# A change to a kernel

A Trainium2 kernel in raw Bass. Each change is traced through the code before it is run; then its result is given, and at the end why.

## The inputs

The reference program's inputs, by name, type and shape:

~~~text
x: float32 [4, 128, 128, 128]
L0_conv_ln0_g: float32 [128]
L0_conv_ln0_b: float32 [128]
L0_conv_ln1_g: float32 [128]
L0_conv_ln1_b: float32 [128]
L0_conv_ln2_g: float32 [128]
L0_conv_ln2_b: float32 [128]
L0_conv_W_out: float32 [128, 128]
L0_conv_W_whiten: float32 [128, 128]
L0_conv_W_key: float32 [512, 128]
L0_conv_W_recep: float32 [128, 128]
L0_conv_W_value: float32 [128, 512]
L0_ffn_router_w: float32 [128, 8]
L0_ffn_router_b: float32 [8]
L0_ffn_expert_w: float32 [8, 128, 128]
L0_ffn_expert_b: float32 [8, 128]
~~~

## The kernel

This version passes the check below. Parts that the changes do not touch are left out, as marked.

~~~python
from contextlib import ExitStack
import concourse.bass as bass
from concourse import mybir
P = 128
TILES = 4
TOKENS = TILES * P
SLOTS = 2
UNROLL = 4
ACT = mybir.ActivationFunctionType
ALU = mybir.AluOpType
F32 = mybir.dt.float32
F32R = mybir.dt.float32r
U32 = mybir.dt.uint32
EPS_CHANNEL = 1e-6
EPS = 1e-5
DEPTH = 7
FIRST_LOOPED = 9
X, T0, T1, X1 = range(4)
Z2_TURN = 0
SCALAR_TILE = 1
BLOCK = 32
PAIRS = 3
TANH_BLOCK = 1
ATT_FIRST = (2, 3)
SUM_ORDER = (0, 2, 1, 3)
def metaformer_layer(
    nc: bass.Bass,
    x: bass.AP,
    ln0_g: bass.AP,
    ln0_b: bass.AP,
    ln1_g: bass.AP,
    ln1_b: bass.AP,
    ln2_g: bass.AP,
    ln2_b: bass.AP,
    w_out_t: bass.AP,
# ... lines 36 to 45 left out
):
    B, C, H, W = x.shape
    HID = w_key_t.shape[1]
    HB = HID // P
    E = router_w.shape[1]
    HALF = E // 2
    PER_IMAGE = H * W // TOKENS
    GROUPS = B * PER_IMAGE
    CHUNKS = 2 * TILES
    VECTOR_TILES = [t for t in range(TILES) if t != SCALAR_TILE]
    VECTORS = TILES - 1
    QUADS = P // BLOCK
    assert C == P and H * W % TOKENS == 0 and HALF * P == TOKENS and HB == 4 and E == 8
    ROUNDS = (GROUPS - 3 - FIRST_LOOPED) // UNROLL
    last_looped = FIRST_LOOPED + ROUNDS * UNROLL
    swapped = {GROUPS - 3: GROUPS - 2, GROUPS - 2: GROUPS - 3}
    x_groups = x.rearrange("b c h w -> b c (h w)").rearrange("b c (n t) -> c b n t", t=TOKENS)
    out_groups = out.rearrange("b c h w -> b c (h w)").rearrange("b c (n t) -> c b n t", t=TOKENS)
    with ExitStack() as ctx:
        def sb(name, shape, dt=F32):
            return ctx.enter_context(nc.sbuf_tensor(name, shape, dt))
        def sem(name):
            return ctx.enter_context(nc.semaphore(name))
        psum = ctx.enter_context(nc.psum_tensor("psum", [P, 8 * TOKENS], F32))
        bank = [psum[:, i * TOKENS:(i + 1) * TOKENS] for i in range(8)]
        turn_a, att, value, turn_b = bank[0], bank[1], bank[5], bank[7]
        hidden = [bank[3], bank[4], bank[5], bank[6]]
        expert_means, rout_means = (bank[2], bank[6]), bank[1][:, 0:router_w.shape[1]]
        expert_pairs = [psum[:, i * TOKENS:(i + 2) * TOKENS] for i in (3, 5, 1)]
        def tiled(t):
            return t[:].rearrange("p (t c) -> p t c", t=TILES)
        ident = sb("ident", [P, P])
        over_c = sb("over_c", [P, P])
        less_over_c = sb("less_over_c", [P, P])
        minus_half = sb("minus_half", [P, 3, TILES])
        eps_rows = sb("eps_rows", [P, 4, TILES])
        expert_ids = sb("expert_ids", [P, TILES * 2, E])
# ... lines 83 to 112 left out
        z1 = sb("z1", [P, TILES, C])
# ... lines 114 to 123 left out
        x1 = sb("x1", [P, UNROLL, TILES, C])
# ... lines 125 to 136 left out
        weighted = sb("weighted", [P, UNROLL, E, TOKENS])
        paced = sb("paced", [P, 3, UNROLL])
# ... lines 139 to 149 left out
        y_stored = [sem(f"y_stored{i}") for i in range(SLOTS)]
        z1_turned, z2_turned, z3_turned = (sem(n) for n in ("z1_turned", "z2_turned", "z3_turned"))
        att_done, recep_done, value_done, router_done = (
            sem(n) for n in ("att_done", "recep_done", "value_done", "router_done"))
        last_y_turned, last_y_ready, last_y_stored = sem("last_y_turned"), sem("last_y_ready"), sem("last_y_stored")
        key_done = sem("key_done")
        experts_done = sem("experts_done")
        x_tok_ready, z1_ready, silu_ready, z2_ready, z2_hi_ready = (
            sem(n) for n in ("x_tok_ready", "z1_ready", "silu_ready", "z2_ready", "z2_hi_ready"))
        z2_full_ready, z3_full_ready = sem("z2_full_ready"), sem("z3_full_ready")
        relu_ready, squared_ready = sem("relu_ready"), sem("squared_ready")
        gate_ready, z3_ready, z3_hi_ready, gap_tanh_ready, y_ready = (
            sem(n) for n in ("gate_ready", "z3_ready", "z3_hi_ready", "gap_tanh_ready", "y_ready"))
        weighted_scalar_ready = sem("weighted_scalar_ready")
        bn_ready, var_eps_ready = sem("bn_ready"), sem("var_eps_ready")
        bn_x1_ready, var_x1_ready = sem("bn_x1_ready"), sem("var_x1_ready")
        centred_ready, t0_ready, t1_ready, z2_lo_ready = (
            sem(n) for n in ("centred_ready", "t0_ready", "t1_ready", "z2_lo_ready"))
        gated_kv_ready, x1_ready, z3_lo_ready = (sem(n) for n in ("gated_kv_ready", "x1_ready", "z3_lo_ready"))
        logits_ready = sem("logits_ready")
        top_logit_ready, top_index_ready, logit_gap_ready, top_prob_ready, one_hot_ready, one_hot_weighted, gates_ready = (
            sem(n) for n in ("top_logit_ready", "top_index_ready", "logit_gap_ready", "top_prob_ready",
                             "one_hot_ready", "one_hot_weighted", "gates_ready"))
        weighted_ready = sem("weighted_ready")
        rstd_t_ready, shift_t_ready = sem("rstd_t_ready"), sem("shift_t_ready")
        rstd_x1_ready, shift_x1_ready = sem("rstd_x1_ready"), sem("shift_x1_ready")
        carried_ready = sem("carried_ready")
        halves_added, quarters_added, experts_added = (
            sem(n) for n in ("halves_added", "quarters_added", "experts_added"))
        y_sum_ready = sem("y_sum_ready")
        def y_group(place):
            return swapped.get(place, place) if isinstance(place, int) else place
        def direct(g):
            return isinstance(g, int) and g >= GROUPS - 2
        def count(g, per=1, extra=0):
            return (g + 1) * per + extra
        def live(g):
            return 0 <= g < GROUPS if isinstance(g, int) else True
        def wait_for(eng, semaphore, g, per=1, extra=0):
            if live(g):
                eng.wait_ge(semaphore, count(g, per, extra))
        def wait_first(eng, *choices):
            for semaphore, g, per, extra in choices:
                if live(g):
                    eng.wait_ge(semaphore, count(g, per, extra))
                    return
        def wait_weighted(eng, g, t):
            if t == SCALAR_TILE:
                eng.wait_ge(weighted_scalar_ready, count(g))
            else:
                eng.wait_ge(weighted_ready, count(g - 1, VECTORS, VECTOR_TILES.index(t) + 1))
        def quad(t, i):
            return t[i * BLOCK:(i + 1) * BLOCK, :].rearrange("r (j n) -> r j n", j=QUADS)
        def quad_of(groups, g, i):
            image = groups[:, g // PER_IMAGE, g % PER_IMAGE, :]
            return image[:, i * P:(i + 1) * P].rearrange("(j r) n -> r j n", r=BLOCK)
        def block_order(t):
            return t.rearrange("p (j t a) -> p t j a", j=QUADS, t=TILES)
        def tokens_of(t, j):
            return t[:].rearrange("c (t j r) -> c j t r", t=TILES, j=QUADS)[:, j]
        def lasts(place):
            return sum(direct(y_group(i)) for i in range(place + 1))
        def y_count(place):
            return place + 1 - lasts(place) if isinstance(place, int) else count(place)
        def statistics_rows(s):
            rows = [row for row, g in ((X, s + 1), (T0, s), (T1, s - 1)) if live(g)]
            return (rows[0], rows[-1] + 1) if rows else None
        def run_steps(eng, step, prepare={}):
            for s in range(FIRST_LOOPED):
                if s in prepare:
                    prepare[s]()
                step(s, s % UNROLL)
            with nc.Fori(0, ROUNDS, engines=(eng.engine,), hint_back_edge=True, head_slot={eng.engine: 0}) as turn:
                for i in range(UNROLL):
                    step(turn * UNROLL + FIRST_LOOPED + i, (FIRST_LOOPED + i) % UNROLL)
            for s in range(last_looped, GROUPS + DEPTH):
                step(s, s % UNROLL)
        block = ctx.enter_context(nc.Block())
        @block.sync
        def _(sp):
            def load_x(g, k):
                wait_for(sp, x_tok_ready, g - 2)
                for i in range(QUADS):
                    sp.dma_start(quad(x_in[:, k, :], i), quad_of(x_groups, g, i)).then_inc(x_loaded[k], 16)
            load_x(0, 0)
            sp.dma_start(ident[:], identity).then_inc(ident_loaded, 16)
            load_x(1, 1)
            def step(s, q):
                k = q % SLOTS
                if live(s + 3):
                    load_x(s + 3, 1 - k)
                place = s - 7
                if live(place):
                    g = y_group(place)
                    if direct(g):
                        sp.wait_ge(last_y_ready, lasts(place))
                        sp.dma_start(out_groups[:, g // PER_IMAGE, g % PER_IMAGE, :], y_out[:, 1 - k, :]).then_inc(last_y_stored, 16)
                    else:
                        sp.wait_ge(y_ready, y_count(place))
                        for i in range(QUADS):
                            sp.dma_start(quad_of(out_groups, g, i), quad(y_out[:, 1 - k, :], i)).then_inc(y_stored[1 - k], 16)
            load_x(2, 0)
            run_steps(sp, step)
            for k in range(SLOTS):
                sp.wait_ge(y_stored[k], 64 * ((GROUPS + 1 - k) // 2 - (2 if k == (GROUPS - 1) % SLOTS else 0)))
            sp.wait_ge(last_y_stored, 32)
        @block.tensor
        def _(pe):
            def split_product(dst, lhs_hi, lhs_lo, rhs_hi, rhs_lo):
                pe.matmul(dst, lhs_hi, rhs_hi, start=True, stop=False)
                pe.matmul(dst, lhs_hi, rhs_lo, start=False, stop=False)
                return pe.matmul(dst, lhs_lo, rhs_hi, start=False, stop=True)
            def keep_busy(n):
                pe.wait_ge(fills_ready, 1)
                for _ in range(n):
                    pe.matmul(bank[2][:, 0:P], over_c[:], less_over_c[:], start=True, stop=True)
            def merge_mix():
                keep_busy(24)
                pe.wait_ge(mix_loaded, 16 * MIX_LOADS)
                pe.wait_ge(fills_ready, 1)
                pe.matmul(bank[3][:], whiten[:], keyrecep[:, 0:HID], start=True, stop=True)
                pe.matmul(bank[4][:, 0:C], whiten[:], keyrecep[:, HID:], start=True, stop=True).then_inc(merged_done, 1)
                keep_busy(14)
            def prepare_means():
                pe.wait_ge(scaled_ready, 1)
                pe.matmul(bank[5][:], over_c[:], scaled[:, 0:HID], start=True, stop=True)
                pe.matmul(bank[0][:, 0:C], over_c[:], scaled[:, HID:], start=True, stop=True).then_inc(mix_means_done, 1)
                pe.wait_ge(experts_loaded, 16 * EXPERT_LOADS)
                for h, means in enumerate(expert_means):
                    part = slice(h * TOKENS, (h + 1) * TOKENS)
                    pe.matmul(means[:], less_over_c[:], raw_exp[:, part], start=True, stop=False)
                    pe.matmul(means[:], over_c[0:1, :], exp_bias[:, part], start=False, stop=True)
                pe.wait_ge(t1_ready, 1)
                pe.matmul(rout_means, less_over_c[:], raw_rout[:], start=True, stop=False)
                pe.matmul(rout_means, over_c[0:1, :], rout_bias[:], start=False, stop=True).then_inc(expert_means_done, 1)
                pe.wait_ge(full_ready, 1)
            def turn(dst, src_tile, done):
                for i in range(TILES):
                    last = pe.transpose(dst[:, i * P:(i + 1) * P], src_tile(i), ident[:])
                last.then_inc(done, 1)
            def turn_sum(dst, g, done):
                slot = g % UNROLL
                for n, i in enumerate(SUM_ORDER):
                    wait_weighted(pe, g, i)
                    tok = slice(i * P, (i + 1) * P)
                    for e in range(E + 1):
                        last = pe.matmul(dst[:, tok], weighted[:, slot, e, tok] if e < E else x1[:, slot, i, :], ident[:],
                                         is_transpose=True, start=(e == 0 and n == 0), stop=(e == E), skip_group_check=True)
                last.then_inc(done, 1)
            def step(s, q):
                k = q % SLOTS
                g = s - 4
                if live(g):
                    wait_for(pe, z3_ready, g)
                    wait_for(pe, silu_ready, s - 2)
                    turn(turn_b, lambda t: z3[:, t, :], z3_turned)
                g = s - 3
                if live(g):
                    wait_for(pe, squared_ready, g, HB)
                    if live(s - 5):
                        wait_weighted(pe, s - 5, SCALAR_TILE)
                for t in range(TILES):
                    g = s - 3
                    if live(g):
                        for j in range(HB):
                            last = pe.matmul(value[:, t * C:(t + 1) * C], squared[:, j, t * P:(t + 1) * P], wvalue[:, j, :],
                                             start=(j == 0), stop=(j == HB - 1))
                        if t == TILES - 1:
                            last.then_inc(value_done, 1)
                    g = s - 2
                    if t == Z2_TURN and live(g):
                        wait_for(pe, z2_ready, g)
                        wait_for(pe, gate_ready, s - 3)
                        turn(turn_a, lambda t: z2[:, t, :], z2_turned)
                if isinstance(s, int) and s - 5 in (GROUPS - 2, GROUPS - 1):
                    turn_sum((turn_a, turn_b)[s - 3 - GROUPS], s - 5, last_y_turned)
                g = s - 1
                if live(g):
                    wait_for(pe, z1_ready, g)
                    wait_first(pe, (z3_lo_ready, s - 4, 1, 0), (silu_ready, s - 2, 1, 0))
                    turn(turn_b, lambda t: z1[:, t, :], z1_turned)
                g = s - 4
                if live(g):
                    wait_for(pe, z3_full_ready, g)
                    if live(s - 5):
                        wait_weighted(pe, s - 5, 3)
                    else:
                        wait_for(pe, relu_ready, s - 3, HB)
                    for j in range(QUADS):
                        last = pe.matmul(hidden[1][j * BLOCK:(j + 1) * BLOCK, 0:P], full_rout[:], tokens_of(z3_full, j),
                                         start=True, stop=True, tile_position=(0, j * BLOCK))
                    last.then_inc(router_done, 1)
                def multiply_key():
                    wait_for(pe, z2_lo_ready, s - 2)
                    if isinstance(s, int) and s == 2:
                        pe.wait_ge(weights_split, 1)
                        pe.wait_ge(full_ready, 3)
                    for j in range(HB):
                        g = s - 2
                        if live(g):
                            if j == 1:
                                wait_first(pe, (logits_ready, s - 4, 1, 0), (relu_ready, s - 3, HB, 0))
                            elif live(s - 5):
                                wait_weighted(pe, s - 5, 3 if j == 0 else 1)
                            else:
                                wait_for(pe, relu_ready, s - 3, HB)
                            if j == 2:
                                wait_for(pe, gated_kv_ready, s - 3)
                            cut = slice(j * P, (j + 1) * P)
                            split_product(hidden[j][:], mix_hi[:, cut], mix_lo[:, cut], z2_hi[:], z2_lo[:]).then_inc(key_done, 1)
                def multiply_att():
                    g = s - 1
                    if live(g):
                        wait_for(pe, silu_ready, g)
                        if isinstance(g, int) and g == 0:
                            pe.wait_ge(rows_doubled, 1)
# ... lines 366 to 371 left out
                        for t in range(TILES):
                            last = pe.matmul(att[:, t * C:(t + 1) * C], silu[:, t * P:(t + 1) * P], wout[:], start=True, stop=True)
                        last.then_inc(att_done, 1)
                if isinstance(s, int) and s in ATT_FIRST:
                    multiply_att()
# ... lines 377 to 381 left out
                if live(g):
                    wait_for(pe, z2_full_ready, g)
                    for t in range(TILES):
                        tok = slice(t * P, (t + 1) * P)
                        last = pe.matmul(turn_a[:, t * C:(t + 1) * C], z2_full[:, tok], full[:, HID:], start=True, stop=True)
                    last.then_inc(recep_done, 1)
                g = s - 4
                if live(g):
                    wait_for(pe, z3_lo_ready, g)
                    if isinstance(g, int) and g == 0:
                        pe.wait_ge(weights_split, 2)
# ... lines 393 to 416 left out
        def _(act):
            def load(dst, source, loaded):
                act.dma_start(dst, source).then_inc(loaded, 16)
            def normalise(dst, src, row, ready):
                for t in range(TILES):
                    last = act.activation(dst[:, t, :], src[:, t, :], ACT.Identity,
                                          bias=shift[:, row, t:t + 1], scale=rstd[:, row, t:t + 1])
                last.then_inc(ready, 1)
            def step(s, q):
                k = q % SLOTS
                g = s - 4
                if live(g):
                    wait_for(act, z3_turned, g)
                    wait_for(act, experts_done, g - 1, CHUNKS)
                    act.activation(z3_hi[:], turn_b[:], ACT.Identity, bias=1.0).then_inc(z3_hi_ready, 1)
                    wait_for(act, router_done, g - 1)
                    act.activation(z3_full[:], turn_b[:], ACT.Identity, bias=1.0).then_inc(z3_full_ready, 1)
                def split_z2():
                    g = s - 2
                    if live(g):
                        wait_for(act, z2_turned, g)
                        wait_for(act, recep_done, g - 1)
                        act.activation(z2_hi[:], turn_a[:], ACT.Identity, bias=1.0).then_inc(z2_hi_ready, 1)
                def normalise_z1():
                    g = s - 1
                    if live(g):
                        act.wait_ge(shift_t_ready, count(g))
                        wait_for(act, z1_turned, g - 1)
                        normalise(z1, t0[:, 1 - k], T0, z1_ready)
                if isinstance(s, int) and s == 2:
# ... lines 447 to 451 left out
                def copy_z2():
                    g = s - 2
                    if live(g):
                        wait_for(act, z2_lo_ready, g)
                        act.activation(z2_full[:], turn_a[:], ACT.Identity, bias=1.0).then_inc(z2_full_ready, 1)
                def make_silu():
                    g = s - 1
                    if live(g):
                        wait_for(act, z1_turned, g)
                        wait_for(act, att_done, g - 1)
                        act.activation(silu[:], turn_b[:], ACT.Silu, bias=b1_col, scale=g1_col).then_inc(silu_ready, 1)
                if isinstance(s, int) and s == 2:
                    make_silu()
# ... lines 465 to 468 left out
                for j in range(HB + 1):
# ... lines 470 to 477 left out
                            act.wait_ge(relu_ready, count(g - 1, HB, j))
                            act.activation(squared[:, j - 1, :], relu[:, j - 1, :], ACT.Square).then_inc(squared_ready, 1)
                    g = s - 4
                    if j == TANH_BLOCK and live(g):
                        wait_for(act, logit_gap_ready, g)
                        act.activation(gap_tanh[:], logit_gap[:], ACT.Tanh, scale=0.5).then_inc(gap_tanh_ready, 1)
                g = s - 2
                if live(g):
                    wait_for(act, recep_done, g)
                    wait_for(act, gated_kv_ready, g - 1)
                    act.activation(gate_tanh[:], turn_a[:], ACT.Tanh, scale=0.5).then_inc(gate_ready, 1)
                place = s - 7
                if live(place) and direct(y_group(place)):
                    act.wait_ge(last_y_turned, lasts(place))
                    if lasts(place) == 1:
                        act.wait_ge(y_stored[1 - k], load_count(place - 2, 1 - k))
                    else:
                        act.wait_ge(last_y_stored, 16)
                    act.activation(y_out[:, 1 - k, :].rearrange("c (i t a) -> c t i a", i=QUADS, t=TILES),
                                   (turn_a, turn_b)[lasts(place) - 1].rearrange("c (t i a) -> c t i a", i=QUADS, t=TILES), ACT.Copy).then_inc(last_y_ready, 1)
                g = s - 3
                if live(g):
                    act.wait_ge(shift_x1_ready, count(g))
                    wait_for(act, z3_turned, g - 1)
                    normalise(z3, x1[:, (q - 3) % UNROLL], X1, z3_ready)
                g = s - 4
                if live(g):
                    wait_for(act, gates_ready, g)
                    wait_for(act, y_ready, g - UNROLL)
                    t = SCALAR_TILE
                    act.wait_ge(experts_done, count(g - 1, CHUNKS, 2 * t + 2))
                    for e in range(E):
                        last = act.activation(weighted[:, q, e, t * C:(t + 1) * C], expert_pairs[t % PAIRS][:, e * C:(e + 1) * C], ACT.Copy,
                                              scale=gates[:, t, e:e + 1])
                    last.then_inc(weighted_scalar_ready, 1)
                g = s - 1
                if live(g):
# ... lines 515 to 535 left out
        def _(dve):
            def prepare_rows():
                dve.wait_ge(rows_loaded, 16 * ROW_LOADS)
                dve.tensor_scalar(g0_row[:], g0_row[:], 2.0 * (1.0 + EPS) ** -0.5, None, ALU.mult)
                dve.tensor_scalar(b0_row[:], b0_row[:], 2.0, None, ALU.mult)
                dve.tensor_scalar(wout[:], wout[:], 2.0, None, ALU.mult).then_inc(rows_doubled, 1)
                dve.wait_ge(rows_doubled, 1)
            def prepare_mix():
                dve.wait_ge(mix_loaded, 16 * MIX_LOADS)
                dve.tensor_tensor(b2_less_g2, b2_col, g2_col, ALU.subtract).then_inc(b2_less_g2_ready, 1)
                dve.wait_ge(merged_done, 1)
                dve.tensor_copy(merged[:, 0:HID], bank[3][:])
                dve.tensor_copy(merged[:, HID:], bank[4][:, 0:C]).then_inc(merged_ready, 1)
                dve.wait_ge(b2_less_g2_ready, 1)
                dve.wait_ge(merged_ready, 1)
                dve.tensor_scalar(scaled[:], merged[:], b2_less_g2, None, ALU.mult).then_inc(scaled_ready, 1)
            def finish_mix():
                dve.wait_ge(mix_means_done, 1)
                dve.scalar_tensor_tensor(full[:, 0:HID], merged[:, 0:HID], g2_col, bank[5][:], ALU.mult, ALU.add)
                dve.scalar_tensor_tensor(full[:, HID:HID + C], merged[:, HID:], g2_col, bank[0][:, 0:C], ALU.mult, ALU.add
                                         ).then_inc(full_ready, 1)
                dve.wait_ge(full_ready, 1)
                dve.tensor_copy(mix_hi[:], full[:, 0:HID]).then_inc(weights_hi_ready, 1)
                dve.wait_ge(weights_hi_ready, 1)
                dve.tensor_tensor(mix_lo[:], full[:, 0:HID], mix_hi[:].bitcast(F32), ALU.subtract).then_inc(weights_split, 1)
            def finish_experts():
                dve.wait_ge(expert_means_done, 1)
                dve.tensor_tensor(full_rout[:, 0:E], rout_means, raw_rout[:], ALU.add).then_inc(full_ready, 1)
                for h, means in enumerate(expert_means):
                    part = slice(h * TOKENS, (h + 1) * TOKENS)
                    last = dve.tensor_tensor(full_exp[:, part], means[:], raw_exp[:, part], ALU.add)
                last.then_inc(full_ready, 1)
            def split_experts():
                dve.wait_ge(full_ready, 3)
                dve.tensor_copy(exp_hi[:], full_exp[:]).then_inc(weights_hi_ready, 1)
                dve.wait_ge(weights_hi_ready, 2)
                dve.tensor_tensor(exp_lo[:], full_exp[:], exp_hi[:].bitcast(F32), ALU.subtract).then_inc(weights_split, 1)
            def pair_statistics(src, row, pairs=range(TILES // 2)):
                for i in pairs:
                    last = dve.bn_stats(bn[:, row, i, :], src[:, 2 * i:2 * i + 2, :].rearrange("p j c -> p c j"))
                return last
            moments = bn[:].rearrange("p r i (j f) -> p r (i j) f", j=2)
            def moments_to_rows(rows, done):
                dve.tensor_scalar(neg_mean[:, rows], moments[:, rows, :, 1], -1.0, None, ALU.mult)
                dve.scalar_tensor_tensor(var_eps[:, rows], moments[:, rows, :, 2], 1.0 / C, eps_rows[:, rows], ALU.mult, ALU.add
                                         ).then_inc(done, 1)
            def turn_x(g, q, k):
                dve.wait_ge(x_loaded[k], load_count(g, k))
                wait_for(dve, carried_ready, g - UNROLL, 16)
                dve.transpose(x_tok[:, q].rearrange("p t (j r) -> p t j r", r=BLOCK), block_order(x_in[:, k, :])).then_inc(x_tok_ready, 1)
            def make_centred(g, q):
                dve.wait_ge(rstd_t_ready, count(g))
                for t in range(TILES):
                    last = dve.scalar_tensor_tensor(centred[:, t, :], x_tok[:, q, t, :], neg_mean[:, X, t:t + 1], g0_row[:],
                                                    ALU.add, ALU.mult)
                last.then_inc(centred_ready, 1)
            def prepare_first():
                turn_x(0, 0, 0)
                dve.wait_ge(x_tok_ready, 1)
                pair_statistics(x_tok[:, 0], X).then_inc(bn_ready, 1)
                dve.wait_ge(constants_ready, 1)
                dve.wait_ge(bn_ready, 1)
                moments_to_rows(slice(X, X + 1), var_eps_ready)
                prepare_rows()
                make_centred(0, 0)
                turn_x(1, 1, 1)
                dve.wait_ge(x_tok_ready, 2)
                pair_statistics(x_tok[:, 1], X)
            def step(s, q):
                k = q % SLOTS
                def make_t0():
                    if live(s):
                        dve.wait_ge(centred_ready, count(s))
                        for t in range(TILES):
                            last = dve.scalar_tensor_tensor(t0[:, k, t, :], centred[:, t, :], rstd[:, X, t:t + 1], b0_row[:],
                                                            ALU.mult, ALU.add)
                        last.then_inc(t0_ready, 1)
                if not isinstance(s, int) or s != 2:
                    make_t0()
                if live(s - 4):
                    wait_for(dve, z3_hi_ready, s - 4)
                    wait_for(dve, z3_full_ready, s - 4)
                    dve.scalar_tensor_tensor(z3_lo[:], turn_b[:], 1.0, z3_hi[:].bitcast(F32), ALU.add, ALU.subtract
                                             ).then_inc(z3_lo_ready, 1)
                if live(s - 2):
                    wait_for(dve, z2_hi_ready, s - 2)
                    dve.scalar_tensor_tensor(z2_lo[:], turn_a[:], 1.0, z2_hi[:].bitcast(F32), ALU.add, ALU.subtract
                                             ).then_inc(z2_lo_ready, 1)
                if isinstance(s, int) and s == 2:
                    finish_experts()
                    make_t0()
                if live(s - 3):
                    wait_for(dve, value_done, s - 3)
                    if not live(s - 2):
                        wait_for(dve, gate_ready, s - 3)
                    dve.scalar_tensor_tensor(gated_kv[:], gate_tanh[:], 1.0, value[:], ALU.add, ALU.mult
                                             ).then_inc(gated_kv_ready, 1)
                if live(s - 4):
                    wait_for(dve, router_done, s - 4)
                    dve.transpose(logits[:].rearrange("p t e -> p (t e)"), hidden[1][:, 0:P]).then_inc(logits_ready, 1)
                if live(s - 3):
                    dve.wait_ge(gated_kv_ready, count(s - 3))
                    wait_for(dve, carried_ready, s - 3, 16)
                    wait_for(dve, y_sum_ready, s - 7, 16)
                    dve.tensor_tensor(x1[:, (q - 3) % UNROLL], tiled(gated_kv), t1[:, (q - 3) % UNROLL], ALU.add).then_inc(x1_ready, 1)
                wait_for(dve, logits_ready, s - 4)
                if live(s):
                    dve.wait_ge(t0_ready, count(s))
                    last_bn = pair_statistics(t0[:, k], T0)
                if live(s - 4):
                    for t in range(TILES):
                        last = dve.max(top_logit[:, t, :], logits[:, t, 0:E])
                    last.then_inc(top_logit_ready, 1)
                if live(s - 3):
                    dve.wait_ge(x1_ready, count(s - 3))
# ... lines 651 to 654 left out
                if live(s - 3):
                    pair_statistics(x1[:, (q - 3) % UNROLL], X1, range(1, TILES // 2)).then_inc(bn_x1_ready, 1)
                if live(s - 4):
                    for t in range(TILES):
                        last = dve.max_index(top_index[:, t, :], top_logit[:, t, :], logits[:, t, 0:E])
                    last.then_inc(top_index_ready, 1)
                if live(s - 3):
                    dve.wait_ge(bn_x1_ready, count(s - 3))
                    wait_for(dve, shift_x1_ready, s - 4)
                    moments_to_rows(slice(X1, X1 + 1), var_x1_ready)
                if live(s - 4):
# ... lines 666 to 668 left out
                    wait_for(dve, gap_tanh_ready, s - 4)
                    dve.tensor_scalar(top_prob[:], gap_tanh[:], 0.5, 0.5, ALU.mult, ALU.add).then_inc(top_prob_ready, 1)
                if live(s - 1):
                    wait_for(dve, att_done, s - 1)
                    dve.tensor_tensor(t1[:, (q - 1) % UNROLL], tiled(att), t0[:, 1 - k], ALU.add).then_inc(t1_ready, 1)
                if live(s - 4):
                    dve.wait_ge(top_prob_ready, count(s - 4))
# ... lines 676 to 684 left out
                if live(s - 4):
                    dve.wait_ge(one_hot_weighted, count(s - 4))
                    dve.tensor_tensor(gates[:], one_hot[:, :, 0, :], one_hot[:, :, 1, :], ALU.add).then_inc(gates_ready, 1)
                if rows:
                    dve.wait_ge(bn_ready, count(s + 1))
                    if not isinstance(s, int) or s > 0:
                        dve.wait_ge(shift_t_ready, count(s - 1))
                    moments_to_rows(slice(*rows), var_eps_ready)
                if isinstance(s, int) and s == 1:
                    finish_mix()
                def weigh(t):
                    dve.wait_ge(experts_done, count(s - 5, CHUNKS, 2 * t + 2))
                    dve.tensor_tensor(weighted[:, q, :, t * C:(t + 1) * C], expert_pairs[t % PAIRS].rearrange("p (e c) -> p e c", e=E),
                                      gates[:, t, :].unsqueeze(2).to_broadcast([P, E, C]), ALU.mult).then_inc(weighted_ready, 1)
                place = s - 7
                if live(place) and not direct(y_group(place)):
                    g = y_group(place)
                    slot = g % UNROLL if isinstance(g, int) else (q - 7) % UNROLL
                    wait_for(dve, y_sum_ready, g, 16)
                    if live(place - 2):
                        dve.wait_ge(y_stored[1 - k], load_count(place - 2, 1 - k))
                    dve.transpose(block_order(y_out[:, 1 - k, :]), weighted[:, slot, 0].rearrange("p (t j r) -> p t j r", t=TILES, r=BLOCK)
                                  ).then_inc(y_ready, 1)
                if live(s - 4):
                    dve.wait_ge(gates_ready, count(s - 4))
                    weigh(0)
                if live(s + 2):
                    turn_x(s + 2, (q + 2) % UNROLL, k)
                    dve.wait_ge(x_tok_ready, count(s + 2))
                    pair_statistics(x_tok[:, (q + 2) % UNROLL], X)
                if live(s - 4):
                    weigh(2)
                    weigh(3)
                if live(s + 1):
                    make_centred(s + 1, (q + 1) % UNROLL)
            run_steps(dve, step, {0: prepare_first, 1: prepare_mix, 4: split_experts})
        @block.gpsimd
        def _(pool):
            pool.memset(over_c[:], 1.0 / C)
            pool.memset(less_over_c[:], -1.0 / C).then_inc(fills_ready, 1)
            for e in range(E):
                pool.memset(expert_ids[:, :, e:e + 1], float(e))
            for row, eps in ((X, EPS * EPS_CHANNEL / (1.0 + EPS)), (T1, 4 * EPS), (T0, 4 * EPS), (X1, EPS)):
                pool.memset(eps_rows[:, row, :], eps)
            pool.memset(full_rout[:], 0.0)
            pool.memset(minus_half[:], -0.5).then_inc(constants_ready, 1)
            pool.wait_ge(constants_ready, 1)
            def step(s, q):
                k = q % SLOTS
                def add_halves(slot, n, done):
                    pool.dma_start(weighted[:, slot, 0:n].rearrange("p e t -> p (e t)"),
                                   weighted[:, slot, n:2 * n].rearrange("p e t -> p (e t)"), accum_op=ALU.add).then_inc(done, 16)
                def add_tokens(dst, src, done):
                    pool.dma_start(dst, src, accum_op=ALU.add).then_inc(done, 16)
                if live(s - 5) and not direct(s - 5):
                    wait_weighted(pool, s - 5, SCALAR_TILE)
                    wait_weighted(pool, s - 5, TILES - 1)
                    pool.tensor_tensor(paced[:, 0, q:q + 1], minus_half[:, 0, 0:1], minus_half[:, 0, 0:1], ALU.add)
                    add_halves((q - 5) % UNROLL, 4, halves_added)
                if live(s - 2):
                    wait_for(pool, z2_ready, s - 2)
                    if live(s + 1):
                        wait_for(pool, x_tok_ready, s + 1)
                    else:
                        wait_for(pool, carried_ready, s - 3, 16)
                if not direct(s - 6):
                    wait_for(pool, quarters_added, s - 6, 16)
                if live(s - 2) or live(s - 6):
                    pool.tensor_tensor(paced[:, 1, q:q + 1], minus_half[:, 0, 0:1], minus_half[:, 0, 0:1], ALU.add)
                if live(s - 2):
                    slot = (q - 2) % UNROLL
                    add_tokens(t1[:, slot].rearrange("p t c -> p (t c)"), x_tok[:, slot].rearrange("p t c -> p (t c)"), carried_ready)
                if live(s - 6) and not direct(s - 6):
                    add_halves((q - 6) % UNROLL, 1, experts_added)
                if live(s - 3):
                    wait_for(pool, var_x1_ready, s - 3)
                    wait_for(pool, z3_ready, s - 4)
                    pool.tensor_tensor(rstd[:, X1], var_eps[:, X1], minus_half[:, 0], ALU.pow).then_inc(rstd_x1_ready, 1)
                    wait_for(pool, rstd_x1_ready, s - 3)
                    pool.tensor_tensor(shift[:, X1], neg_mean[:, X1], rstd[:, X1], ALU.mult).then_inc(shift_x1_ready, 1)
                if statistics_rows(s):
                    pool.wait_ge(var_eps_ready, count(s + 1))
                if live(s) or live(s - 1):
                    lo, hi = (X if live(s + 1) else T0 if live(s) else T1), (T1 if live(s - 1) else T0) + 1
                    wait_for(pool, z1_ready, s - 1)
                    wait_for(pool, z2_ready, s - 2)
                    wait_for(pool, t0_ready, s)
                    pool.tensor_tensor(rstd[:, lo:hi], var_eps[:, lo:hi], minus_half[:, 0:hi - lo], ALU.pow).then_inc(rstd_t_ready, 1)
                    rows = slice(max(lo, T0), hi)
                    pool.wait_ge(rstd_t_ready, count(s + 1))
                    pool.tensor_tensor(shift[:, rows], neg_mean[:, rows], rstd[:, rows], ALU.mult).then_inc(shift_t_ready, 1)
                if live(s - 6) and not direct(s - 6):
                    wait_for(pool, experts_added, s - 6, 16)
                    wait_for(pool, y_sum_ready, s - 7, 16)
                if not direct(s - 5):
                    wait_for(pool, halves_added, s - 5, 16)
                if live(s - 5) or live(s - 6):
                    pool.tensor_tensor(paced[:, 2, q:q + 1], minus_half[:, 0, 0:1], minus_half[:, 0, 0:1], ALU.add)
                if live(s - 6) and not direct(s - 6):
                    slot = (q - 6) % UNROLL
                    add_tokens(weighted[:, slot, 0], x1[:, slot].rearrange("p t c -> p (t c)"), y_sum_ready)
                if live(s - 5) and not direct(s - 5):
                    add_halves((q - 5) % UNROLL, 2, quarters_added)
            pool.wait_ge(var_eps_ready, 1)
            pool.tensor_tensor(rstd[:, X], var_eps[:, X], minus_half[:, 0], ALU.pow).then_inc(rstd_t_ready, 1)
            run_steps(pool, step)
ROW_LOADS, MIX_LOADS, EXPERT_LOADS = 3, 7, 5
def load_count(g, k):
    return (g // 2 + 1) * 64 if isinstance(g, int) else (g - k + 2) * 32
def kernel(**inputs):
    import numpy as np
    import concourse.bacc as bacc
    from concourse.bass_utils import run_bass_kernel_spmd
    p = "L0_conv_"
# ... lines 799 to 814 left out
    args = [nc.dram_tensor(n, a.shape, mybir.dt.from_np(a.dtype), kind="ExternalInput").ap() for n, a in arrays.items()]
    args.append(nc.dram_tensor("out", arrays["in_x"].shape, F32, kind="ExternalOutput").ap())
# ... lines 817 to 820 left out
~~~

## The check

Each version is built for the chip and then run in the instruction-level simulator with its race detector on. The run must end, and the outputs must be finite and agree with the reference within bounds. A version can fail by a data race, a semaphore race, a deadlock, NaN or inf, wrong values, a read of memory that it has not written, or a refusal by the build. The simulator fills memory that was never written with NaN and refuses most reads of bytes that still belong to an earlier tile.

## Change 1, to the kernel above

~~~diff
--- before.py
+++ after.py
@@ -20,6 +20,7 @@
 SCALAR_TILE = 1
 BLOCK = 32
 PAIRS = 3
+PAIRED_TILES = (0, 2)
 TANH_BLOCK = 1
 ATT_FIRST = (2, 3)
 SUM_ORDER = (0, 2, 1, 3)
@@ -58,7 +59,6 @@
     assert C == P and H * W % TOKENS == 0 and HALF * P == TOKENS and HB == 4 and E == 8
     ROUNDS = (GROUPS - 3 - FIRST_LOOPED) // UNROLL
     last_looped = FIRST_LOOPED + ROUNDS * UNROLL
-    swapped = {GROUPS - 3: GROUPS - 2, GROUPS - 2: GROUPS - 3}
     x_groups = x.rearrange("b c h w -> b c (h w)").rearrange("b c (n t) -> c b n t", t=TOKENS)
     out_groups = out.rearrange("b c h w -> b c (h w)").rearrange("b c (n t) -> c b n t", t=TOKENS)
     with ExitStack() as ctx:
@@ -176,9 +176,11 @@
         carried_ready = sem("carried_ready")
         halves_added, quarters_added, experts_added = (
             sem(n) for n in ("halves_added", "quarters_added", "experts_added"))
-        y_sum_ready = sem("y_sum_ready")
-        def y_group(place):
-            return swapped.get(place, place) if isinstance(place, int) else place
+        y_sum_ready, paired_ready = sem("y_sum_ready"), sem("paired_ready")
+        def halved(g):
+            return isinstance(g, int) and g == GROUPS - 3
+        def paired_count(g, t):
+            return t + 1 if halved(g) else TILES + (g - GROUPS + 2) * len(PAIRED_TILES) + PAIRED_TILES.index(t) + 1
         def direct(g):
             return isinstance(g, int) and g >= GROUPS - 2
         def count(g, per=1, extra=0):
@@ -208,7 +210,7 @@
         def tokens_of(t, j):
             return t[:].rearrange("c (t j r) -> c j t r", t=TILES, j=QUADS)[:, j]
         def lasts(place):
-            return sum(direct(y_group(i)) for i in range(place + 1))
+            return sum(direct(i) for i in range(place + 1))
         def y_count(place):
             return place + 1 - lasts(place) if isinstance(place, int) else count(place)
         def statistics_rows(s):
@@ -240,7 +242,7 @@
                     load_x(s + 3, 1 - k)
                 place = s - 7
                 if live(place):
-                    g = y_group(place)
+                    g = place
                     if direct(g):
                         sp.wait_ge(last_y_ready, lasts(place))
                         sp.dma_start(out_groups[:, g // PER_IMAGE, g % PER_IMAGE, :], y_out[:, 1 - k, :]).then_inc(last_y_stored, 16)
@@ -251,7 +253,7 @@
             load_x(2, 0)
             run_steps(sp, step)
             for k in range(SLOTS):
-                sp.wait_ge(y_stored[k], 64 * ((GROUPS + 1 - k) // 2 - (2 if k == (GROUPS - 1) % SLOTS else 0)))
+                sp.wait_ge(y_stored[k], 64 * ((GROUPS + 1 - k) // 2 - 1))
             sp.wait_ge(last_y_stored, 32)
         @block.tensor
         def _(pe):
@@ -290,11 +292,15 @@
             def turn_sum(dst, g, done):
                 slot = g % UNROLL
                 for n, i in enumerate(SUM_ORDER):
+                    terms = E
                     wait_weighted(pe, g, i)
+                    if i in PAIRED_TILES:
+                        terms = E // 2
+                        pe.wait_ge(paired_ready, paired_count(g, i))
                     tok = slice(i * P, (i + 1) * P)
-                    for e in range(E + 1):
-                        last = pe.matmul(dst[:, tok], weighted[:, slot, e, tok] if e < E else x1[:, slot, i, :], ident[:],
-                                         is_transpose=True, start=(e == 0 and n == 0), stop=(e == E), skip_group_check=True)
+                    for e in range(terms + 1):
+                        last = pe.matmul(dst[:, tok], weighted[:, slot, e, tok] if e < terms else x1[:, slot, i, :], ident[:],
+                                         is_transpose=True, start=(e == 0 and n == 0), stop=(e == terms), skip_group_check=True)
                 last.then_inc(done, 1)
             def step(s, q):
                 k = q % SLOTS
@@ -323,11 +329,6 @@
                         turn(turn_a, lambda t: z2[:, t, :], z2_turned)
                 if isinstance(s, int) and s - 5 in (GROUPS - 2, GROUPS - 1):
                     turn_sum((turn_a, turn_b)[s - 3 - GROUPS], s - 5, last_y_turned)
-                g = s - 1
-                if live(g):
-                    wait_for(pe, z1_ready, g)
-                    wait_first(pe, (z3_lo_ready, s - 4, 1, 0), (silu_ready, s - 2, 1, 0))
-                    turn(turn_b, lambda t: z1[:, t, :], z1_turned)
                 g = s - 4
                 if live(g):
                     wait_for(pe, z3_full_ready, g)
@@ -339,6 +340,11 @@
                         last = pe.matmul(hidden[1][j * BLOCK:(j + 1) * BLOCK, 0:P], full_rout[:], tokens_of(z3_full, j),
                                          start=True, stop=True, tile_position=(0, j * BLOCK))
                     last.then_inc(router_done, 1)
+                g = s - 1
+                if live(g):
+                    wait_for(pe, z1_ready, g)
+                    wait_first(pe, (z3_lo_ready, s - 4, 1, 0), (silu_ready, s - 2, 1, 0))
+                    turn(turn_b, lambda t: z1[:, t, :], z1_turned)
                 def multiply_key():
                     wait_for(pe, z2_lo_ready, s - 2)
                     if isinstance(s, int) and s == 2:
@@ -487,12 +493,9 @@
                     wait_for(act, gated_kv_ready, g - 1)
                     act.activation(gate_tanh[:], turn_a[:], ACT.Tanh, scale=0.5).then_inc(gate_ready, 1)
                 place = s - 7
-                if live(place) and direct(y_group(place)):
+                if live(place) and direct(place):
                     act.wait_ge(last_y_turned, lasts(place))
-                    if lasts(place) == 1:
-                        act.wait_ge(y_stored[1 - k], load_count(place - 2, 1 - k))
-                    else:
-                        act.wait_ge(last_y_stored, 16)
+                    act.wait_ge(y_stored[1 - k], load_count(place - 2, 1 - k))
                     act.activation(y_out[:, 1 - k, :].rearrange("c (i t a) -> c t i a", i=QUADS, t=TILES),
                                    (turn_a, turn_b)[lasts(place) - 1].rearrange("c (t i a) -> c t i a", i=QUADS, t=TILES), ACT.Copy).then_inc(last_y_ready, 1)
                 g = s - 3
@@ -617,6 +620,13 @@
                     wait_for(dve, z3_full_ready, s - 4)
                     dve.scalar_tensor_tensor(z3_lo[:], turn_b[:], 1.0, z3_hi[:].bitcast(F32), ALU.add, ALU.subtract
                                              ).then_inc(z3_lo_ready, 1)
+                def add_halves_of(g, t):
+                    wait_weighted(dve, g, t)
+                    low, high = (weighted[:, g % UNROLL, e:e + E // 2, t * C:(t + 1) * C] for e in (0, E // 2))
+                    dve.tensor_tensor(low, low, high, ALU.add).then_inc(paired_ready, 1)
+                if halved(s - 5):
+                    for t in range(1, TILES):
+                        add_halves_of(s - 5, t)
                 if live(s - 2):
                     wait_for(dve, z2_hi_ready, s - 2)
                     dve.scalar_tensor_tensor(z2_lo[:], turn_a[:], 1.0, z2_hi[:].bitcast(F32), ALU.add, ALU.subtract
@@ -697,8 +707,8 @@
                     dve.tensor_tensor(weighted[:, q, :, t * C:(t + 1) * C], expert_pairs[t % PAIRS].rearrange("p (e c) -> p e c", e=E),
                                       gates[:, t, :].unsqueeze(2).to_broadcast([P, E, C]), ALU.mult).then_inc(weighted_ready, 1)
                 place = s - 7
-                if live(place) and not direct(y_group(place)):
-                    g = y_group(place)
+                if live(place) and not direct(place):
+                    g = place
                     slot = g % UNROLL if isinstance(g, int) else (q - 7) % UNROLL
                     wait_for(dve, y_sum_ready, g, 16)
                     if live(place - 2):
@@ -708,12 +718,16 @@
                 if live(s - 4):
                     dve.wait_ge(gates_ready, count(s - 4))
                     weigh(0)
+                    if halved(s - 4) or direct(s - 4):
+                        add_halves_of(s - 4, 0)
                 if live(s + 2):
                     turn_x(s + 2, (q + 2) % UNROLL, k)
                     dve.wait_ge(x_tok_ready, count(s + 2))
                     pair_statistics(x_tok[:, (q + 2) % UNROLL], X)
                 if live(s - 4):
                     weigh(2)
+                    if direct(s - 4):
+                        add_halves_of(s - 4, 2)
                     weigh(3)
                 if live(s + 1):
                     make_centred(s + 1, (q + 1) % UNROLL)
@@ -736,7 +750,12 @@
                                    weighted[:, slot, n:2 * n].rearrange("p e t -> p (e t)"), accum_op=ALU.add).then_inc(done, 16)
                 def add_tokens(dst, src, done):
                     pool.dma_start(dst, src, accum_op=ALU.add).then_inc(done, 16)
-                if live(s - 5) and not direct(s - 5):
+                if halved(s - 5):
+                    pool.wait_ge(paired_ready, TILES)
+                    wait_for(pool, quarters_added, s - 6, 16)
+                    pool.tensor_tensor(paced[:, 0, q:q + 1], minus_half[:, 0, 0:1], minus_half[:, 0, 0:1], ALU.add)
+                    add_halves((q - 5) % UNROLL, 2, quarters_added)
+                elif live(s - 5) and not direct(s - 5):
                     wait_weighted(pool, s - 5, SCALAR_TILE)
                     wait_weighted(pool, s - 5, TILES - 1)
                     pool.tensor_tensor(paced[:, 0, q:q + 1], minus_half[:, 0, 0:1], minus_half[:, 0, 0:1], ALU.add)
@@ -776,14 +795,14 @@
                 if live(s - 6) and not direct(s - 6):
                     wait_for(pool, experts_added, s - 6, 16)
                     wait_for(pool, y_sum_ready, s - 7, 16)
-                if not direct(s - 5):
+                if not direct(s - 5) and not halved(s - 5):
                     wait_for(pool, halves_added, s - 5, 16)
                 if live(s - 5) or live(s - 6):
                     pool.tensor_tensor(paced[:, 2, q:q + 1], minus_half[:, 0, 0:1], minus_half[:, 0, 0:1], ALU.add)
                 if live(s - 6) and not direct(s - 6):
                     slot = (q - 6) % UNROLL
                     add_tokens(weighted[:, slot, 0], x1[:, slot].rearrange("p t c -> p (t c)"), y_sum_ready)
-                if live(s - 5) and not direct(s - 5):
+                if live(s - 5) and not direct(s - 5) and not halved(s - 5):
                     add_halves((q - 5) % UNROLL, 2, quarters_added)
             pool.wait_ge(var_eps_ready, 1)
             pool.tensor_tensor(rstd[:, X], var_eps[:, X], minus_half[:, 0], ALU.pow).then_inc(rstd_t_ready, 1)
~~~

### Trace

1. The diff in order.
   - New constant `PAIRED_TILES = (0, 2)`; `swapped` and `y_group` go.
   - New semaphore `paired_ready`, helpers `halved`, `paired_count`; `lasts` counts `direct(i)`.
   - SP: the place is the group; the last `y_stored` wait uses `- 1` for both slots.
   - PE: `turn_sum` takes 4 experts plus x1 on tiles 0 and 2 after a `paired_ready` wait; the z1 turn (bank 7) moves behind the router product (bank 4).
   - ACT: both direct copies wait on `y_stored[1 - k]`.
   - DVE: `add_halves_of` added at three places, in place on `weighted`; places unswapped.
   - Pool: group GROUPS-3 skips the 4-expert DMA and starts with its 2-expert DMA.
   Write N for GROUPS.

2. Are the new branches reached only with integers? `last_looped = FIRST_LOOPED + ROUNDS * UNROLL` is at most N-3, so the hardware loop ends at s = N-4 or earlier. The branches fire at s = N+1 (`halved(s-4)`), N+2, N+3 and N+4 (the `PAIRED_TILES` branch of `turn_sum`), all unrolled. In the loop, `halved` and `direct` return False through `isinstance`. The slot `g % UNROLL` equals the q written by `weigh`, because g = s-4. This closes.

3. Values of `paired_ready`, all incremented by DVE:
   - s = N+1: tile 0 of N-3 gives 1.
   - s = N+2: tiles 1, 2, 3 of N-3 give 4, then N-2 tile 0 gives 5 and tile 2 gives 6.
   - s = N+3: N-1 gives 7 and 8.
   `paired_count(N-2, 0)` is 4+0+0+1 = 5, tile 2 is 6; N-1 gives 7 and 8. Pool's wait for `TILES` is 4. One strict-FIFO engine makes all increments, so no value can be reached by a different set of them.

4. Does `add_halves_of` read its input too early? `wait_weighted(dve, g, t)` precedes it. For tile 0 it asks 3g+1, for 2 it asks 3g+2, for 3 it asks 3g+3; these are the counts of the matching `weigh` calls. Tile 1 waits `weighted_scalar_ready` at g+1, written by ACT's last copy. The same-engine read-after-write, which the Trainium skill says DRAIN does not make safe, thus has a semaphore. Both operands are SBUF F32 [128, 4, 128] views starting at partition 0, so the different-quadrant hazard is absent. The output coincides exactly with the first input. The generator is unpacked at once, giving experts 0:4 and 4:8.

5. Are the sums right? For N-3, all four tiles fold 8 experts to 4. Pool then runs `add_halves(slot, 2, quarters_added)`, adding 2:4 to 0:2; at s = N+3 it adds 1:2 to 0:1, then x1. That totals eight experts. For N-2 and N-1, tiles 0 and 2 fold to 4 and PE sums 4 plus x1; tiles 1 and 3 keep 8 terms. `start` is still true only on the first matmul into the bank, and `stop=(e == terms)` moves to the new last one. Later tiles use disjoint columns whose bits were cleared by that start, so each first write overwrites. Values agree.

6. Can the Pool DMA race? At s = N+2 Pool waits for `paired_ready` 4, which covers every DVE write of N-3, and DVE tile 1 had waited for ACT. It also waits `quarters_added` for N-4, (N-3)*16, before adding another 16, so the two DMAs do not share the counter in flight. The repeated wait for N-4 further down is already met. At s = N+3 the wait for N-3 is (N-2)*16, the total from all of groups 0..N-3. The experts DMA of N-4 uses another slot. The experts DMA of N-3 follows that quarters wait.

7. Does the missing `halves_added` increment for N-3 starve a wait? The wait is skipped by `not halved(s - 5)` at N+2, and later `direct(s - 5)` holds, also for N and above. Nobody else printed waits on it. This closes.

8. Deadlock through the new DVE waits at N+2: tile 1 needs ACT's copy of N-3 at ACT step N+1. That needs gates (DVE step N+1), `experts_done` (PE step N+1) and `y_ready` of N-7 (DVE step N). ACT's earlier z3 normalise needs `shift_x1_ready` for N-2, from Pool step N+1. Pool step N+2 waits for DVE's tiles 1 to 3, which come before any DVE wait on Pool step N+2's results. Nothing points backwards.

9. The moved z1 turn. Does anything the router needs depend on the turn of the same step? Router waits `z3_full_ready` (first in ACT's step, behind earlier router and expert work) and `wait_weighted(pe, s - 5, 3)`, from DVE step s-1; at s = 4 it waits `relu_ready` of group 1, whose products were issued in step 3. None uses `z1_turned` of step s. The turn keeps its own waits: `z3_lo_ready(s-4)`, and DVE issues z3_lo after `z3_hi_ready` and `z3_full_ready`, so every bank 7 reader is done. The router writes bank 4 guarded by its unchanged wait, and `multiply_key` j = 1 still waits `logits_ready`. att still follows the turn. Parts of ACT's step and `multiply_att` are left out; the printed dependencies show no cycle.

10. PSUM for the final sums. PE writes turn_a at s = N+3; turn_a's last reader is gate_tanh of N-1 at ACT step N+1. In SUM_ORDER the first guard is tile 0 of N-2, whose DVE step is N+2. Does that cover ACT's read? Not by itself on name alone: but DVE at step N+2 waits, for `gated_kv` with `not live(s - 2)`, on `gate_ready` of N-1 before `weigh(0)`. That orders ACT's read; DVE's own z2_lo is earlier still. turn_b at N+4: tile 0 of N-1 comes after z3_lo of N-1, which waited for z3_hi and z3_full. Both are ordered.

11. Output places. Place N-3 (s = N+4) transposes group N-3 after `y_sum_ready` (N-2)*16 from Pool step N+3. Place N-2 (s = N+5) has lasts 1 and reads turn_a; place N-1 (s = N+6) has lasts 2 and reads turn_b. ACT waits for `y_stored` of place-2: groups N-4 and N-3, both non-direct, same parity, so `load_count` equals the slot's full total. The two direct places now use opposite slots, so dropping the `last_y_stored` 16 wait leaves no reuse unguarded. SP's `y_count(N-3)` is N-2, the number of DVE transposes. The end waits are slot total minus one group each, plus 32 for the two direct stores. Consistent.

12. Slot reuse of `weighted`: N-1's slot previously held N-5, read by DVE at step N+2 before `weigh` at N+3, and ACT still waits `y_ready` at N-4 counts. No group follows that would overwrite the folded slots.

13. Forecast: no fault was found. The riskiest new access is Pool's early accumulate DMA on group N-3's slot, closed by `pool.wait_ge(paired_ready, TILES)` together with `wait_for(pool, quarters_added, s - 6, 16)`. The residual risk lies in left-out ACT lines. A pass is expected.

Verdict before the run: it passes the check (chance of passing: 87 in 100).

### Result

The version passed the check. It also gave the right result on a Trainium2 chip.

## Why change 1 passed

A near version failed with a semaphore race:

~~~text
SemaphoreRace: Pool (I-5301) waits for semaphore $173 quarters_added >= 2000, which can be met by Pool (I-5296) (incremented it to 2000) and also by Pool (I-5299) (incremented it to 2016): on hardware the wait may pass after either.
~~~

From that version to this one:

~~~diff
--- before.py
+++ after.py
@@ -753,4 +753,5 @@
                 if halved(s - 5):
                     pool.wait_ge(paired_ready, TILES)
+                    wait_for(pool, quarters_added, s - 6, 16)
                     pool.tensor_tensor(paced[:, 0, q:q + 1], minus_half[:, 0, 0:1], minus_half[:, 0, 0:1], ALU.add)
                     add_halves((q - 5) % UNROLL, 2, quarters_added)
~~~

The risk is the early `add_halves((q - 5) % UNROLL, 2, quarters_added)` for group GROUPS-3. In the original order each `quarters_added` DMA was issued at the end of a step, after that step's `wait_for(pool, quarters_added, s - 6, 16)`, so only one increment was ever outstanding at that wait. The `halved(s - 5)` branch issues the DMA at the head of step GROUPS+2, before that wait.

The near version had no wait on `quarters_added` in front of it, only the one on `paired_ready`. Its later wait asks for `count(GROUPS-4) * 16`, that is (GROUPS-3)*16. The message gives 2000, so GROUPS is 128. I-5296, likely the DMA of GROUPS-4, brings 2000; I-5299, likely the early one, brings 2016. Wait I-5301 could pass after either.

The single added line `wait_for(pool, quarters_added, s - 6, 16)` holds the early DMA until 2000 has arrived, so its increment to 2016 is ordered after the increments that the later wait counts, and is safe. The message states the rule; the Trainium skill's DMA page agrees: a DMA's 16 increments come from engines that finish independently, so with two DMAs in flight on one semaphore, a wait meant for the first can pass on increments of the second. The last hunk keeps the group from issuing this DMA a second time.

The trace in hindsight. The forecast was right, and for the right cause. Step 6 decided it: it saw that the added wait stops the two DMAs from sharing the counter in flight and that the repeated wait is then already met. Its values (N-3)*16 and (N-2)*16 recount to 2000 and 2016 for 128 groups, matching the near version's message.

Step 8 and step 9 rested partly on left-out lines of `step` and `multiply_att`; the pass settles their deadlock doubt for the simulator, and the chip gave the right result in its run. The counts 4 and 5 to 8 on `paired_ready` and 63*64 per slot on `y_stored` recount correctly.

To carry over. When a change issues a DMA earlier in a step, check whether a later wait on the same semaphore was meant for the previous DMA; unless that wait also counts the moved DMA's increment, await the earlier DMA's full count before the moved one is issued, as here, or give the moved one a semaphore of its own.
